# A change to a kernel

A Trainium2 kernel in raw Bass. Each change is traced through the code before it is run; then its result is given, and at the end why.

## The inputs

From the reference program:

~~~python
kernel_name = 'mk_xattn_seq_d2_seqx_r4_0e3ea5'
~~~

The reference program's inputs, by name, type and shape:

~~~text
x: float32 [8, 256, 512]
ctx_2048: float32 [8, 256, 512]
mask_1x1xSxS2_fc1: float32 [1, 1, 256, 256]
mask_Bx1xSxS2_ff1: float32 [8, 1, 256, 256]
L0_xattn_ln1_w: float32 [512]
L0_xattn_ln1_b: float32 [512]
L0_xattn_ln2_w: float32 [512]
L0_xattn_ln2_b: float32 [512]
L0_xattn_maa_x: float32 [512]
L0_xattn_maa_w: float32 [512]
L0_xattn_maa_k: float32 [512]
L0_xattn_maa_v: float32 [512]
L0_xattn_maa_r: float32 [512]
L0_xattn_maa_g: float32 [512]
L0_xattn_maa_w1: float32 [512, 160]
L0_xattn_maa_w2: float32 [5, 32, 512]
L0_xattn_time_decay: float32 [512]
L0_xattn_decay_w1: float32 [512, 64]
L0_xattn_decay_w2: float32 [64, 512]
L0_xattn_faaaa: float32 [32, 16, 1]
L0_xattn_Wr: float32 [512, 512]
L0_xattn_Wk: float32 [512, 512]
L0_xattn_Wv: float32 [512, 512]
L0_xattn_Wg: float32 [512, 512]
L0_xattn_Wo: float32 [512, 512]
L0_xattn_gn_w: float32 [512]
L0_xattn_gn_b: float32 [512]
L0_xattn_fmaa_k: float32 [512]
L0_xattn_fmaa_r: float32 [512]
L0_xattn_fWk: float32 [512, 512]
L0_xattn_fWr: float32 [512, 512]
L0_xattn_fWv: float32 [512, 512]
L1_xattn_ln1_s: float32 [512]
L1_xattn_ln1_b: float32 [512]
L1_xattn_w_qkv: float32 [512, 1536]
L1_xattn_b_qkv: float32 [1536]
L1_xattn_w_ao: float32 [512, 512]
L1_xattn_b_ao: float32 [512]
L1_xattn_ln2_s: float32 [512]
L1_xattn_ln2_b: float32 [512]
L1_xattn_w_q: float32 [512, 512]
L1_xattn_b_q: float32 [512]
L1_xattn_w_kv: float32 [512, 1024]
L1_xattn_b_kv: float32 [1024]
L1_xattn_w_co: float32 [512, 512]
L1_xattn_b_co: float32 [512]
L1_xattn_ln3_s: float32 [512]
L1_xattn_ln3_b: float32 [512]
L1_xattn_w1: float32 [512, 2048]
L1_xattn_b1: float32 [2048]
L1_xattn_w2: float32 [2048, 512]
L1_xattn_b2: float32 [512]
~~~

## The kernel

This version passes the check below. Parts that the changes do not touch are left out, as marked.

~~~python
from contextlib import ExitStack
import concourse.bass as bass
from concourse import mybir
F32 = mybir.dt.float32
F32R = mybir.dt.float32r
ALU = mybir.AluOpType
ACT = mybir.ActivationFunctionType
P = 128
B = 8
L = 256
C = 512
CT = C // P
TT = L // P
S = 16
# ... lines 15 to 19 left out
DD = 64
FF = 4 * C
# ... lines 22 to 27 stand in the diff
TIME_VECS = ["ln1_w", "ln1_b", "maa_x", "time_decay", "faaaa", "gn_w", "gn_b"]
MIXES = ["maa_w", "maa_k", "maa_v", "maa_r", "maa_g"]
CHAN_VECS = ["ln2_w", "ln2_b", "fmaa_k", "fmaa_r"]
class Count:
    def __init__(self, sem, per, ahead=0):
        self.sem, self.per, self.ahead = sem, per, ahead
    def at(self, n, k):
        return (n + self.ahead) * self.per + k
    def all(self, n):
        return (n + self.ahead + 1) * self.per
def counter(held, nc, phase):
    def make(name, per, ahead=0):
# ... lines 40 to 46 left out
def grant(eng, counts):
    for c in counts:
        if c.ahead:
            eng.sem_inc(c.sem, c.ahead * c.per)
# ... lines 51 to 53 left out
        for par in range(2):
# ... lines 55 to 61 left out
        for par in (1, 0):
# ... lines 63 to 69 left out
        for par in (1, 0):
# ... lines 71 to 75 left out
class LayerNorm:
    def __init__(self, ctx, nc, name, sem, x, x_loaded, turned, turned_free, out, out_free, scale, shift, ident, half,
                 passed, parts=1, slots=CT):
        sb = lambda tile, shape: ctx.enter_context(nc.sbuf_tensor(f"{name}_ln_{tile}", shape, F32))
        self.nc, self.x, self.x_loaded, self.passed = nc, x, x_loaded, passed
        self.turned, self.turned_free, self.out, self.out_free = turned, turned_free, out, out_free
        self.scale, self.shift, self.ident, self.half = scale, shift, ident, half
        self.stats = sb("stats", [P, TT, 6])
# ... lines 84 to 95 stand in the diff
        self.out_done = sem("ln_out_done", parts)
    def vector_moments(self, dve, n, par, with_eps=True):
        dve.wait_ge(self.x_loaded.sem, self.x_loaded.all(n))
        for t in range(TT):
            r = dve.bn_stats(self.stats[:, t, :], self.x[par][:, t, :])
        r.then_inc(self.stats_done.sem, 1)
        dve.wait_ge(self.stats_done.sem, self.stats_done.all(n))
        dve.sem_inc(self.passed.sem, 1)
        for t in range(TT):
            r = dve.bn_aggr(self.moments[:, t, :], self.stats[:, t, :])
        r.then_inc(self.moments_done.sem, 1)
        if not with_eps:
            return
        dve.wait_ge(self.moments_done.sem, self.moments_done.all(n))
        dve.tensor_scalar(self.var[:, :], self.moments[:, :, 1], EPS, None, ALU.add).then_inc(self.var_done.sem, 1)
    def gpsimd_rstd(self, pool, n):
        pool.wait_ge(self.var_done.sem, self.var_done.all(n))
        pool.tensor_tensor(self.rstd[:, :], self.var[:, :], self.half[:, 0:TT], ALU.pow).then_inc(self.rstd_done.sem, 1)
    def scalar_std(self, act, n, eps):
        act.wait_ge(self.moments_done.sem, self.moments_done.all(n))
        act.activation(self.rstd[:, :], self.moments[:, :, 1], ACT.Sqrt, bias=eps).then_inc(self.std_done.sem, 1)
# ... lines 117 to 122 stand in the diff
        for t in range(TT):
            r = dve.tensor_scalar(self.normed[:, t, :], self.x[par][:, t, :], self.moments[:, t, 0:1],
                                  self.rstd[:, t:t + 1], ALU.subtract, ALU.mult)
        r.then_inc(self.normed_done.sem, 1)
    def channels(self, part):
        return range(part * CT // self.parts, (part + 1) * CT // self.parts)
    def tensor_turn(self, pe, n, part=0):
        pe.wait_ge(self.normed_done.sem, self.normed_done.all(n))
        self.turned_free(pe, n, part)
        for t in range(TT):
            for c in self.channels(part):
                r = pe.transpose(self.turned[:, c % self.slots, t * P:(t + 1) * P],
                                 self.normed[:, t, c * P:(c + 1) * P], self.ident)
        r.then_inc(self.turned_done.sem, 1)
    def scalar_out(self, act, n, part=0, before=None):
        act.wait_ge(self.turned_done.sem, self.turned_done.at(n, part + 1))
# ... lines 139 to 142 left out
        for c in self.channels(part):
            r = act.activation(self.out(c), self.turned[:, c % self.slots, :], ACT.Identity,
                               bias=self.shift[:, c:c + 1], scale=self.scale[:, c:c + 1])
# ... lines 146 to 155 left out
    def tile(self, i):
        return self.stage[i % self.STAGES][:, :].rearrange("p (c l) -> p c l", l=self.chunks[i][3])
# ... lines 158 to 172 left out
def time_mix(nc, held, x_in, x_out, first_state, v_rows, weights):
    with ExitStack() as ctx:
        def sb(name, shape):
            return ctx.enter_context(nc.sbuf_tensor(f"tm_{name}", shape, F32))
        sem = counter(held, nc, "tm")
        w_proj = {f: sb(f"w_{f}", [P, CT, C]) for f in "vkrgo"}
# ... lines 179 to 182 left out
        w_dec1 = sb("w_dec1", [P, CT, DD])
        w_dec2 = sb("w_dec2", [DD, C])
        vecs = sb("vecs", [P, len(TIME_VECS), CT])
        fixed = sb("fixed", [P, 2, P])
        pick = sb("pick", [P, TQ, QR])
        w_sums = sb("w_sums", [P, CT, C // TQ])
# ... lines 189 to 195 stand in the diff
        unused = sb("unused", [P, 1])
        vec = {name: vecs[:, i, :] for i, name in enumerate(TIME_VECS)}
        ident, head_ones = fixed[:, 0, :], fixed[:, 1, :]
        x = [sb(f"x{i}", [P, TT, C]) for i in range(2)]
# ... lines 200 to 206 stand in the diff
        kT = [sb(f"kT{i}", [P, CT, L + 1]) for i in range(2)]
        vT = sb("vT", [P, CT, L + 1])
# ... lines 209 to 211 left out
        rkf = sb("rkf", [P, CT, L])
        now = [sb(f"now{i}", [P, CT, L]) for i in range(2)]
# ... lines 214 to 220 stand in the diff
        ps_mix, ps_proj, ps_y = bank
        ps_turn = ctx.enter_context(nc.psum_tensor("tm_ps_turn", [P, 2, L], F32))
# ... lines 223 to 228 left out
        res_loaded = sem("res_loaded", 16)
        s0_loaded = sem("s0_loaded", 16)
        v_stored = sem("v_stored", 16 * TQ, 1)
        unit_loaded = [sem(f"unit{r}_loaded", 16 * UNITS // RING) for r in range(RING)]
        x_stored = sem("x_stored", 16, 1)
        consts_done = sem("consts_done", 0)
# ... lines 235 to 238 left out
        mix_acted = sem("mix_acted", 1)
        mix_ps = sem("mix_ps", 5, 1)
        mix_scaled = sem("mix_scaled", 5, 1)
        mix_added = sem("mix_added", 5, 1)
        dec_hidden = sem("dec_hidden", 1)
        dec_acted = sem("dec_acted", 1)
        proj_ps = sem("proj_ps", 5, 1)
        proj_out = sem("proj_out", 5, 1)
        wide_done = sem("wide_done", CT, 1)
# ... lines 248 to 250 left out
        now_done = sem("now_done", 2, 1)
        now_read = sem("now_read", CT, 2)
        kv_done = sem("kv_done", UNITS, 1)
        scanned = sem("scanned", UNITS, 1)
# ... lines 255 to 259 left out
        s0_used = sem("s0_used", UNITS, 2)
        read_out = sem("read_out", UNITS, 2)
        unit_summed = sem("unit_summed", UNITS, 1)
        y_copied = sem("y_copied", 1, 1)
        y_squared = sem("y_squared", 1)
# ... lines 265 to 270 stand in the diff
        yg_done = sem("yg_done", 1, 2)
        out_ps = sem("out_ps", 1)
# ... lines 273 to 278 stand in the diff
        def xa_free(eng, n):
            eng.wait_ge(mix_added.sem, mix_added.all(n - 1))
        ln = LayerNorm(ctx, nc, "tm", sem, x, x_loaded, ps_turn, turn_free, lambda c: xa[:, c, 1:L + 1], xa_free,
# ... lines 282 to 287 stand in the diff
        def _(sp):
            grant(sp, [x_stored, v_stored])
# ... lines 290 to 293 left out
            def load_x(n, par):
                sp.wait_ge(ln.stats_done.sem, ln.stats_done.all(n - 1))
                sp.sem_inc(passed.sem, 1)
                sp.wait_ge(ln.normed_done.sem, ln.normed_done.all(n - 2))
# ... lines 298 to 300 left out
            def load_s0(n, par):
                sp.wait_ge(s0_used.sem, s0_used.all(n - 2))
# ... lines 303 to 312 left out
            def load_unit(n, par, u):
                sp.wait_ge(unit_summed.sem, unit_summed.at(n, u + 1 - RING))
                c, h = u // 2, u % 2
                rows = v_rows[par].rearrange("(h s) l -> h (s l)", s=S)
# ... lines 317 to 355 left out
        def _(dve):
            dve.memset(half[:, :], -0.5).then_inc(consts_done.sem, 1)
            dve.memset(eps[:, :], EPS).then_inc(consts_done.sem, 1)
            dve.memset(kT[0][:, :, 0:1], 0.0).then_inc(consts_done.sem, 1)
# ... lines 360 to 367 stand in the diff
                for c in range(CT):
                    r = dve.tensor_scalar(w_mix1_prev[:, c, :], w_mix1[:, c, :], vec["maa_x"][:, c:c + 1], None, ALU.mult)
                r.then_inc(w_mix_scaled.sem, 1)
                for c in range(CT):
                    r = dve.tensor_scalar(head_bonus[:, c, :], head_ones, vec["faaaa"][:, c:c + 1], None, ALU.mult)
# ... lines 373 to 376 left out
            def shifts(n):
                dve.wait_ge(ln.out_done.sem, ln.out_done.all(n))
                dve.wait_ge(mix_scaled.sem, mix_scaled.all(n - 1))
                dve.tensor_tensor(shift[:, :, :], xa[:, :, 0:L], xa[:, :, 1:L + 1], ALU.subtract)\
                   .then_inc(shift_done.sem, 1)
            def mix(n, j):
# ... lines 383 to 396 stand in the diff
                dve.scalar_tensor_tensor(gT[par][:, :, :], gT[par][:, :, :], 1.0, g_half[:, :, :], ALU.add, ALU.mult)\
                   .then_inc(g_done.sem, 1)
            def rkf_part(n, par):
                dve.wait_ge(proj_out.sem, proj_out.at(n, R))
                dve.wait_ge(now_ps.sem, now_ps.all(n - 1))
                dve.tensor_tensor(rkf[:, :, :], kT[par][:, :, 1:L + 1], rT[par][:, :, :], ALU.mult)\
                   .then_inc(rkf_done.sem, 1)
            def now_part(n, par, i):
                dve.wait_ge(now_ps.sem, now_ps.at(n, i + 1))
                dve.wait_ge(now_read.sem, now_read.all(n - 2))
                dve.tensor_tensor(now[par][:, 2 * i:2 * i + 2, :], ps_turn[:, :, :], vT[:, 2 * i:2 * i + 2, 1:L + 1], ALU.mult)\
                   .then_inc(now_done.sem, 1)
            def centre_wv():
                dve.wait_ge(wv_in.sem, 16)
                dve.tensor_reduce(w_sums[:, :, :], w_proj["v"][:, :, :].rearrange("p k (g r) -> p k g r", r=TQ),
                                  mybir.AxisListType.X, ALU.add).then_inc(wv_summed.sem, 1)
# ... lines 413 to 440 left out
            def unit_read(n, par, u):
                c = u // 2
                buf = unit[u % RING]
                dve.wait_ge(scanned.sem, scanned.at(n, u + 1))
                dve.tensor_tensor(buf[:, :, :], buf[:, :, :],
                                  rT[par][:, c, :].unsqueeze(1).broadcast_to([P, UW, L]), ALU.mult)\
                   .then_inc(read_out.sem, 1)
            def norm_rstd(n):
                dve.wait_ge(std_done.sem, std_done.all(n))
                dve.reciprocal(head_rstd[:, :], head_rstd[:, :]).then_inc(rstd_done.sem, 1)
            def norm_apply(n, i):
                dve.wait_ge(rstd_ps.sem, rstd_ps.at(n, i + 1))
                dve.tensor_tensor(y_sb[:, 2 * i:2 * i + 2, :], y_sb[:, 2 * i:2 * i + 2, :], ps_turn[:, :, :], ALU.mult)\
                   .then_inc(y_normed.sem, 1)
            def gate(n, par):
# ... lines 456 to 486 stand in the diff
                        if 1 <= u < 6:
                            mix(n + 1, u - 1)
                            add(n + 1, u - 1)
                        if u == 3:
                            centre_s0(n + 1, 1 - par)
                        if u == 6:
                            rkf_part(n + 1, 1 - par)
                        if u == 7:
                            now_part(n + 1, 1 - par, 0)
                    if second_next:
# ... lines 497 to 505 stand in the diff
                        if u == 2:
                            norm_rstd(n - 1)
                        if u == 3:
                            norm_apply(n - 1, 0)
                        if u == 4:
                            norm_apply(n - 1, 1)
# ... lines 512 to 517 stand in the diff
                    norm_apply(n, i)
                gate(n, n % 2)
# ... lines 520 to 526 stand in the diff
                pool.wait_ge(unit_loaded[u % RING].sem, unit_loaded[u % RING].at(n, 16 * (u // RING + 1)))
                if u == 0:
                    pool.wait_ge(proj_out.sem, proj_out.at(n, K))
                    pool.wait_ge(s0_centred.sem, s0_centred.all(n))
                    pool.wait_ge(read_out.sem, read_out.at(n - 1, UNITS - 1))
                else:
                    pool.wait_ge(read_out.sem, read_out.at(n, u - 1))
                pool.tensor_tensor(buf[:, :, 1:L], buf[:, :, 1:L],
                                   kT[par][:, c, 1:L].unsqueeze(1).broadcast_to([P, UW, L - 1]), ALU.mult)\
                    .then_inc(kv_done.sem, 1)
                pool.tensor_copy(buf[:, :, 0:1], s0[par][:, c, h * UW:(h + 1) * UW].unsqueeze(2))\
                    .then_inc(s0_used.sem, 1)
# ... lines 539 to 541 left out
                if next_batch:
                    unit_kv(n + 1, 1 - par, 0)
# ... lines 544 to 551 stand in the diff
                act.wait_ge(mix_hidden.sem, mix_hidden.all(n))
                act.wait_ge(mix_ps.sem, mix_ps.all(n - 1))
# ... lines 554 to 556 left out
                r.then_inc(mix_acted.sem, 1)
            def v_out(n, par):
                act.wait_ge(proj_ps.sem, proj_ps.at(n, V))
                act.wait_ge(now_done.sem, now_done.all(n - 1))
                act.wait_ge(v_stored.sem, v_stored.all(n - 1))
                act.wait_ge(read_out.sem, read_out.all(n - 2))
                act.activation(vT[:, :, 1:L + 1], ps_proj[:, :, :], ACT.Copy).then_inc(proj_out.sem, 1)
            def k_out(n, par):
                act.wait_ge(proj_ps.sem, proj_ps.at(n, K))
                act.activation(kT[par][:, :, 1:L + 1], ps_proj[:, :, :], ACT.Copy).then_inc(proj_out.sem, 1)
# ... lines 567 to 578 left out
            def widen(n, c):
                act.wait_ge(proj_out.sem, proj_out.at(n, W))
                act.wait_ge(scanned.sem, scanned.at(n, 2 * c))
                act.activation(wide[:, :, 1:L], decay_e[:, c, 0:L - 1].unsqueeze(1).broadcast_to([P, 2, L - 1]),
                               ACT.Exp, scale=-1.0).then_inc(wide_done.sem, 1)
            def g_out(n, par):
                act.wait_ge(proj_ps.sem, proj_ps.at(n, G))
                act.wait_ge(yg_done.sem, yg_done.all(n - 2))
                act.wait_ge(g_done.sem, g_done.all(n - 1))
                act.activation(gT[par][:, :, :], ps_proj[:, :, :], ACT.Tanh, scale=0.5)
                act.activation(g_half[:, :, :], ps_proj[:, :, :], ACT.Copy, scale=0.5).then_inc(proj_out.sem, 1)
            def y_out(n):
                act.wait_ge(now_read.sem, now_read.all(n))
                act.wait_ge(yg_done.sem, yg_done.all(n - 1))
                act.activation(y_sb[:, :, :], ps_y[:, :, :], ACT.Copy).then_inc(y_copied.sem, 1)
            def y_square(n):
                act.wait_ge(y_copied.sem, y_copied.all(n))
                act.wait_ge(x_added.sem, x_added.all(n - 1))
# ... lines 597 to 608 stand in the diff
                act.dma_start(x_out[n, :, :].rearrange("(t p) c -> p t c", p=P), res[:, :, :])\
                   .then_inc(x_stored.sem, 16)
            def norm_scale(n):
                act.wait_ge(y_normed.sem, y_normed.all(n))
                for c in range(CT):
                    r = act.activation(y_sb[:, c, :], y_sb[:, c, :], ACT.Identity,
                                       bias=vec["gn_b"][:, c:c + 1], scale=vec["gn_w"][:, c:c + 1])
                r.then_inc(y_scaled.sem, 1)
            def turned_out(n, part):
# ... lines 618 to 636 stand in the diff
                if next_batch:
                    mix_tanh(n + 1)
                widen(n, 1)
                if prev_batch:
# ... lines 641 to 646 stand in the diff
                if next_batch:
                    k_out(n + 1, 1 - par)
                if prev_batch:
# ... lines 650 to 674 stand in the diff
            over_four_stages(act, start, step, finish)
        @block.tensor
# ... lines 677 to 685 stand in the diff
                                  start=c == 0, stop=False)
                        r = pe.matmul(ps_turn[0:hi - lo, slot, :], w_mix1_prev[:, c, lo:hi], xa[:, c, 0:L],
                                      start=False, stop=c == CT - 1)
                r.then_inc(mix_hidden.sem, 1)
            def mixer(n, j):
                if j == 0:
                    pe.wait_ge(mix_acted.sem, mix_acted.all(n))
                    pe.wait_ge(mix_scaled.sem, mix_scaled.all(n - 1))
                    pe.wait_ge(x_added.sem, x_added.all(n - 3))
                else:
                    pe.wait_ge(mix_scaled.sem, mix_scaled.at(n, j))
                f = MIXES.index(ORDER[j])
                rows = slice(f % 2 * 64, f % 2 * 64 + 64)
# ... lines 699 to 702 left out
            def project(n, j, f):
                pe.wait_ge(mix_added.sem, mix_added.at(n, j + 1))
# ... lines 705 to 718 stand in the diff
                pe.wait_ge(dec_acted.sem, dec_acted.all(n))
                for c in range(CT):
                    r = pe.matmul(ps_proj[:, c, :], w_dec2[:, c * P:(c + 1) * P], dec_act[:, :],
                                  start=True, stop=True)
                r.then_inc(proj_ps.sem, 1)
            def now_part(n, i, turned):
                if i == 0:
# ... lines 726 to 731 stand in the diff
                    r = pe.matmul(ps_turn[:, c, :], head_bonus[:, 2 * i + c, :], rkf[:, 2 * i + c, :], start=True, stop=True)
                r.then_inc(now_ps.sem, 1)
            def unit_part(n, par, u):
                c, h = u // 2, u % 2
                if u == 0:
                    pe.wait_ge(y_copied.sem, y_copied.all(n - 1))
                pe.wait_ge(read_out.sem, read_out.at(n, u + 1))
                for s in range(UW):
                    j, quad = s % TQ, (h * UW + s) // TQ
                    r = pe.matmul(ps_y[j * QR:(j + 1) * QR, c, :], pick[:, quad, :], unit[u % RING][:, s, :],
# ... lines 742 to 748 stand in the diff
                if later == 2:
                    pe.wait_ge(mix_acted.sem, mix_acted.all(n + 2))
# ... lines 751 to 783 stand in the diff
                project(0, 0, "v")
                mixer(0, 2)
                pe.wait_ge(proj_in.sem, 16 * 4)
                project(0, 1, "k")
                mixer(0, 3)
                decay_hidden(0)
# ... lines 790 to 814 stand in the diff
                        if u == 3:
                            project(n + 1, 1, "k")
# ... lines 817 to 819 left out
                        if u == 5:
                            project(n + 1, 3, "r")
                        if u == 7:
# ... lines 823 to 841 stand in the diff
        def sb(name, shape, dtype=F32):
            return ctx.enter_context(nc.sbuf_tensor(f"cm_{name}", shape, dtype))
        def parts(name, shape):
            return [sb(f"{name}_{part}", shape, F32R) for part in ("hi", "lo")]
        sem = counter(held, nc, "cm")
# ... lines 847 to 856 left out
        shift = sb("shift", [P, CT, L])
        mixed = {f: sb(f"x{f}", [P, CT, L]) for f in "kr"}
# ... lines 859 to 864 left out
        res = sb("res", [P, TT, C])
        ps_turn = ctx.enter_context(nc.psum_tensor("cm_ps_turn", [P, CT, L], F32))
# ... lines 867 to 872 left out
        consts_done = sem("consts_done", 0)
        x_loaded = sem("x_loaded", 16)
        res_loaded = sem("res_loaded", 16)
# ... lines 876 to 889 left out
        x_added = sem("x_added", 1, 1)
        ln = LayerNorm(ctx, nc, "cm", sem, x, x_loaded, ps_turn,
                       lambda eng, n, _: eng.wait_ge(mixed_done["r"].sem, mixed_done["r"].all(n - 1)),
                       lambda c: xc[:, c, 1:L + 1],
                       lambda eng, n: eng.wait_ge(mixed_done["r"].sem, mixed_done["r"].all(n - 1)),
                       vec["ln2_w"], vec["ln2_b"], fixed[:, 0, :], half, passed)
        ln.normed_done.ahead = 2
# ... lines 897 to 927 left out
        def _(dve):
# ... lines 929 to 935 left out
            def mix(n):
                dve.wait_ge(ln.out_done.sem, ln.out_done.all(n))
                dve.tensor_tensor(shift[:, :, :], xc[:, :, 0:L], xc[:, :, 1:L + 1], ALU.subtract)\
                   .then_inc(shift_done.sem, 1)
                dve.wait_ge(shift_done.sem, shift_done.all(n))
                for f in "kr":
                    dve.wait_ge(mixed_split[f].sem, mixed_split[f].all(n - 1))
                    for c in range(CT):
                        r = dve.scalar_tensor_tensor(mixed[f][:, c, :], shift[:, c, :], vec["fmaa_" + f][:, c:c + 1],
                                                     xc[:, c, 1:L + 1], ALU.mult, ALU.add)
                    r.then_inc(mixed_done[f].sem, 1)
# ... lines 947 to 1072 left out
def attention(nc, held, name, x_in, x_out, source, mask, weights, cross):
    with ExitStack() as ctx:
        def sb(tile, shape, dtype=F32):
            return ctx.enter_context(nc.sbuf_tensor(f"{name}_{tile}", shape, dtype))
        def ps(tile):
            return ctx.enter_context(nc.psum_tensor(f"{name}_ps_{tile}", [P, TT, L], F32))
        def parts(tile, shape):
            return [sb(f"{tile}_{part}", shape, F32R) for part in ("hi", "lo")]
        sem = counter(held, nc, name)
        PAIRS = NH // 2
        GROUPS = NH // HC
        LIVE = 4
# ... lines 1085 to 1092 left out
        ident = fixed[:, 0, :]
# ... lines 1094 to 1113 left out
        res = sb("res", [P, TT, C])
        ps_dense = [ps(f"dense{i}") for i in range(2)]
        ps_score = [ps(f"score{i}") for i in range(2)]
        ps_turn = [ps(f"turn{i}") for i in range(2)]
        ps_mixed = [ps(f"mixed{i}") for i in range(2)]
        rows = [p[:, :, :].rearrange("p t l -> p (t l)") for p in ps_dense]
# ... lines 1120 to 1125 left out
        consts_done = sem("consts_done", 0)
# ... lines 1127 to 1130 left out
        res_loaded = sem("res_loaded", 16)
# ... lines 1132 to 1161 left out
        out_ps = sem("out_ps", 2, 1)
        x_added = sem("x_added", 2, 2)
        ln = LayerNorm(ctx, nc, name, sem, x, x_loaded, None, None, None, None,
                       ln_s, ln_b, ident, half, passed, parts=2)
        ln.normed_done.ahead = 2
# ... lines 1167 to 1389 left out
        def _(act):
# ... lines 1391 to 1403 left out
            def ln_out(n, part):
# ... lines 1405 to 1407 left out
                for i in range(2):
                    c = 2 * part + i
                    r = act.activation(lnT[:, c, :], ps_mixed[1][:, i, :], ACT.Identity,
                                       bias=ln_b[:, c:c + 1], scale=ln_s[:, c:c + 1])
# ... lines 1412 to 1424 left out
            def exps(n, par, h):
# ... lines 1426 to 1429 left out
                for t in range(TT):
                    r = act.activation(prob[h % LIVE][:, t, :], low[h % LIVE][:, t, :], ACT.Exp,
                                       bias=low_min[h % LIVE][:, t:t + 1], scale=-1.0,
# ... lines 1433 to 1511 left out
        def _(pe):
# ... lines 1513 to 1525 left out
            def project(ready, w_parts, a_parts, bank, part):
                for i in range(2):
                    m = 2 * part + i
                    for c in range(CT):
                        r = split_product(pe, ps_dense[bank][:, i, :], [w[:, c, m * P:(m + 1) * P] for w in w_parts],
                                          [a[:, c, :] for a in a_parts], c == 0, c == CT - 1)
                r.then_inc(ready.sem, 1)
# ... lines 1533 to 1558 left out
            def mix(n, par, g, next_batch):
                pe.wait_ge(probT_done.sem, probT_done.at(n, HC * (g + 1)))
                if g == 0:
                    pe.wait_ge(v_out.sem, v_out.all(n))
                if g == 1 and next_batch:
                    pe.wait_ge(lnT_done.sem, lnT_done.all(n + 1))
                if g < 2:
                    pe.wait_ge(mixed_done.sem, mixed_done.at(n - 1, g + 1))
                else:
                    pe.wait_ge(raw_done.sem, raw_done.at(n, g - 1))
                for k in range(TT):
                    for j in range(HC):
                        h = HC * g + j
                        r = pe.matmul(ps_mixed[g % 2][j * HD:(j + 1) * HD, g // 2, :], v[par][:, k, h * HD:(h + 1) * HD],
                                      probT[h % TURNED][:, k, :], start=k == 0, stop=k == TT - 1)
                r.then_inc(mixed_ps.sem, 1)
# ... lines 1575 to 1659 left out
def mlp(nc, held, x_in, x_out, weights):
    GROUPS = FF // C
    CHUNKS = 2 * GROUPS
    with ExitStack() as ctx:
        def sb(name, shape, dtype=F32):
            return ctx.enter_context(nc.sbuf_tensor(f"ff_{name}", shape, dtype))
        sem = counter(held, nc, "ff")
# ... lines 1667 to 1683 left out
        ps_turn = ctx.enter_context(nc.psum_tensor("ff_ps_turn", [P, CT, L], F32))
# ... lines 1685 to 1690 left out
        consts_done = sem("consts_done", 0)
# ... lines 1692 to 1705 left out
        out_ps = sem("out_ps", GROUPS, 1)
        x_added = sem("x_added", 1, 1)
        ln = LayerNorm(ctx, nc, "ff", sem, x, x_loaded, ps_turn,
                       lambda eng, n, _: eng.wait_ge(ln_out().sem, ln_out().all(n - 1)),
                       lambda c: lnT[:, c, :],
                       lambda eng, n: eng.wait_ge(ln_done.sem, ln_done.all(n - 1)),
                       vecs[:, 0, :], vecs[:, 1, :], fixed[:, 0, :], half, passed)
        ln.out_done.ahead = 1
# ... lines 1714 to 1841 left out
        def _(act):
# ... lines 1843 to 1849 left out
            def pre_copy(n, g):
                act.wait_ge(hid_ps.sem, hid_ps.at(n, g + 1))
                act.wait_ge(gelu_done.sem, gelu_done.at(n, g - 1))
                for c in range(CT):
                    r = act.activation(pre[g % 2][:, c, :], ps_hid[g % 2][:, c, :], ACT.Identity,
                                       bias=b1[:, g * CT + c:g * CT + c + 1])
# ... lines 1856 to 1883 left out
        def _(pe):
            grant(pe, [ln.turned_done, hid_ps, out_ps])
            pe.wait_ge(first_in.sem, 16 * 3)
            def hidden(n, g):
                if g == 0:
                    pe.wait_ge(ln_done.sem, ln_done.all(n))
                pe.wait_ge(pre_done.sem, pre_done.at(n, g - 1))
                for m in range(CT):
                    cols = slice((g * CT + m) * P, (g * CT + m + 1) * P)
                    for c in range(CT):
                        r = split_product(pe, ps_hid[g % 2][:, m, :], [w[:, c, cols] for w in w1],
                                          [a[:, c, :] for a in lnT_parts], c == 0, c == CT - 1)
                r.then_inc(hid_ps.sem, 1)
            def output(n, g):
                if g == 0:
                    pe.wait_ge(x_added.sem, x_added.all(n - 1))
                pe.wait_ge(hid_done.sem, hid_done.at(n, g + 1))
                for k in range(CT):
                    for t in range(TT):
                        r = split_product(pe, ps_out[:, t, :], [a[g % 2][:, k, t * P:(t + 1) * P] for a in hid],
                                          [w[:, g * CT + k, :] for w in w2], g == 0 and k == 0,
                                          g == GROUPS - 1 and k == CT - 1)
                r.then_inc(out_ps.sem, 1)
# ... lines 1907 to 1950 left out
def fixed_matrices():
# ... lines 1952 to 1955 left out
    fixed = np.stack([np.eye(P, dtype=np.float32), head_ones], axis=1)
    q = np.arange(QR)
    pick = np.stack([(k[:, None] // S == q[None, :] // TQ) & (q[None, :] % TQ == r) for r in range(TQ)],
                    axis=1).astype(np.float32)
# ... lines 1960 to 1966 stand in the diff
    a = {k: np.asarray(v) for k, v in inputs.items()}
    def rows(w):
        return np.ascontiguousarray(w.reshape(-1, P, w.shape[1]).transpose(1, 0, 2))
# ... lines 1970 to 1990 left out
    for p, w, b, ln in (("sa", a[u + "w_qkv"], a[u + "b_qkv"], "ln1"),
                        ("ca", np.concatenate([a[u + "w_q"], a[u + "w_kv"]], axis=1),
                         np.concatenate([a[u + "b_q"], a[u + "b_kv"]]), "ln2")):
# ... lines 1994 to 2004 left out
def kernel(**inputs):
# ... lines 2006 to 2015 left out
    v_rows = [nc.dram_tensor(f"v_rows{i}", (C, L), F32, kind="Internal").ap() for i in range(2)]
# ... lines 2017 to 2019 left out
~~~

## The check

Each version is built for the chip and then run in the instruction-level simulator with its race detector on. The run must end, and the outputs must be finite and agree with the reference within bounds. A version can fail by a data race, a semaphore race, a deadlock, NaN or inf, wrong values, a read of memory that it has not written, or a refusal by the build. The simulator fills memory that was never written with NaN and refuses most reads of bytes that still belong to an earlier tile.

## Change 1, to the kernel above

~~~diff
--- before.py
+++ after.py
@@ -22,6 +22,7 @@
 EPS = 1e-5
 TQ = 4
 QR = P // TQ
+LQ = L // TQ
 UNITS = 8
 UW = S // 2
 RING = 4
@@ -84,12 +85,14 @@
         self.moments = sb("moments", [P, TT, 2])
         self.var = sb("var", [P, TT])
         self.rstd = sb("rstd", [P, TT])
+        self.offset = sb("offset", [P, TT])
         self.normed = sb("normed", [P, TT, C])
         self.stats_done = sem("ln_stats_done", 1, 1)
         self.moments_done = sem("ln_moments_done", 1)
         self.var_done = sem("ln_var_done", 1)
         self.std_done = sem("ln_std_done", 1)
         self.rstd_done = sem("ln_rstd_done", 1)
+        self.offset_done = sem("ln_offset_done", 1)
         self.normed_done = sem("ln_normed_done", 1)
         self.parts, self.slots = parts, slots
         self.turned_done = sem("ln_turned_done", parts, 1)
@@ -117,6 +120,17 @@
     def vector_rstd(self, dve, n):
         dve.wait_ge(self.std_done.sem, self.std_done.all(n))
         dve.reciprocal(self.rstd[:, :], self.rstd[:, :]).then_inc(self.rstd_done.sem, 1)
+    def vector_offset(self, dve, n):
+        dve.wait_ge(self.rstd_done.sem, self.rstd_done.all(n))
+        dve.scalar_tensor_tensor(self.offset[:, :], self.moments[:, :, 0], -1.0, self.rstd[:, :], ALU.mult, ALU.mult)\
+           .then_inc(self.offset_done.sem, 1)
+    def scalar_normalise(self, act, n, par):
+        act.wait_ge(self.offset_done.sem, self.offset_done.all(n))
+        act.wait_ge(self.turned_done.sem, self.turned_done.all(n - 1))
+        for t in range(TT):
+            r = act.activation(self.normed[:, t, :], self.x[par][:, t, :], ACT.Identity,
+                               bias=self.offset[:, t:t + 1], scale=self.rstd[:, t:t + 1])
+        r.then_inc(self.normed_done.sem, 1)
     def vector_normalise(self, dve, n, par):
         dve.wait_ge(self.rstd_done.sem, self.rstd_done.all(n))
         dve.wait_ge(self.turned_done.sem, self.turned_done.all(n - 1))
@@ -189,7 +203,7 @@
         w_means = sb("w_means", [P, CT, C // S])
         s0_sums = sb("s0_sums", [P, CT])
         head_sum = sb("head_sum", [P, CT, C // S])
-        head_out = sb("head_out", [C // S, CT, P])
+        head_out = sb("head_out", [P, CT, P])
         prev = sb("prev", [P, B, CT])
         half = sb("half", [P, TT])
         eps = sb("eps", [P, 1])
@@ -200,7 +214,7 @@
         res = sb("res", [P, TT, C])
         xa = sb("xa", [P, CT, L + 1])
         shift = sb("shift", [P, CT, L])
-        mixed = [sb(f"mixed{i}", [P, CT, L]) for i in range(2)]
+        mixed = [sb(f"mixed{i}", [P, CT, L]) for i in range(3)]
         mix_act = sb("mix_act", [P, 3, L])
         dec_act = sb("dec_act", [DD, L])
         decay_e = sb("decay_e", [P, CT, L])
@@ -214,7 +228,8 @@
         s0 = [sb(f"s0_{i}", [P, CT, S]) for i in range(2)]
         unit = [sb(f"unit{i}", [P, UW, L]) for i in range(RING)]
         y_sb = sb("y_sb", [P, CT, L])
-        head_rstd = sb("head_rstd", [C // S, L])
+        head_rstd = sb("head_rstd", [P, LQ])
+        rstd_quarters = sb("rstd_quarters", [P, TQ, LQ])
         yg = sb("yg", [P, CT, L])
         y_sq = yg
         bank = [ctx.enter_context(nc.psum_tensor(f"tm_ps{i}", [P, CT, L], F32)) for i in range(3)]
@@ -265,6 +280,7 @@
         var_ps = sem("var_ps", 1)
         std_done = sem("std_done", 1, 2)
         rstd_done = sem("rstd_done", 1)
+        rstd_placed = sem("rstd_placed", 1)
         rstd_ps = sem("rstd_ps", 2)
         y_normed = sem("y_normed", 2, 3)
         y_scaled = sem("y_scaled", 1)
@@ -273,6 +289,7 @@
         x_added = sem("x_added", 1, 3)
         def turn_free(eng, n, part):
             if part == 0:
+                eng.wait_ge(now_done.sem, now_done.all(n - 2))
                 eng.wait_ge(y_normed.sem, y_normed.all(n - 3))
             else:
                 eng.wait_ge(ln.out_done.sem, ln.out_done.at(n, 1))
@@ -282,6 +299,7 @@
                        vec["ln1_w"], vec["ln1_b"], ident, half, passed, parts=2, slots=2)
         ORDER = ["maa_v", "maa_k", "maa_w", "maa_r", "maa_g"]
         V, K, W, R, G = range(1, 6)
+        SLOT = [0, 1, 0, 1, 2]
         ln.normed_done.ahead = 2
         block = ctx.enter_context(nc.Block())
         @block.sync
@@ -360,8 +378,9 @@
             dve.memset(kT[1][:, :, 0:1], 0.0).then_inc(consts_done.sem, 1)
             dve.memset(vT[:, :, 0:1], 0.0).then_inc(consts_done.sem, 1)
             dve.memset(wide[:, :, 0:1], 0.0).then_inc(consts_done.sem, 1)
+            dve.memset(rstd_quarters[:, :, :], 0.0).then_inc(consts_done.sem, 1)
             dve.memset(mix_act[:, :, :], 1.0).then_inc(consts_done.sem, 1)
-            grant(dve, [ln.stats_done, ln.normed_done, mix_scaled, mix_added, kv_done, scanned, s0_used, read_out, now_done,
+            grant(dve, [ln.stats_done, mix_scaled, mix_added, kv_done, scanned, s0_used, read_out, now_done,
                         g_done, yg_done, y_normed])
             def scale_weights():
                 dve.wait_ge(first_in.sem, 16 * 5)
@@ -383,14 +402,16 @@
                 dve.wait_ge(mix_ps.sem, mix_ps.at(n, j + 1))
                 if j == 0:
                     dve.wait_ge(shift_done.sem, shift_done.all(n))
+                    dve.wait_ge(proj_ps.sem, proj_ps.at(n - 1, R))
+                elif j == 4:
                     dve.wait_ge(proj_ps.sem, proj_ps.all(n - 1))
-                if j >= 2:
+                elif j >= 2:
                     dve.wait_ge(proj_ps.sem, proj_ps.at(n, j - 1))
-                dve.tensor_tensor(mixed[j % 2][:, :, :], ps_mix[:, :, :], shift[:, :, :], ALU.mult)\
+                dve.tensor_tensor(mixed[SLOT[j]][:, :, :], ps_mix[:, :, :], shift[:, :, :], ALU.mult)\
                    .then_inc(mix_scaled.sem, 1)
             def add(n, j):
                 dve.wait_ge(mix_scaled.sem, mix_scaled.at(n, j + 1))
-                dve.tensor_tensor(mixed[j % 2][:, :, :], mixed[j % 2][:, :, :], xa[:, :, 1:L + 1], ALU.add)\
+                dve.tensor_tensor(mixed[SLOT[j]][:, :, :], mixed[SLOT[j]][:, :, :], xa[:, :, 1:L + 1], ALU.add)\
                    .then_inc(mix_added.sem, 1)
             def silu(n, par):
                 dve.wait_ge(proj_out.sem, proj_out.at(n, G))
@@ -456,31 +477,31 @@
                 dve.wait_ge(y_scaled.sem, y_scaled.all(n))
                 dve.wait_ge(g_done.sem, g_done.all(n))
                 dve.tensor_tensor(yg[:, :, :], y_sb[:, :, :], gT[par][:, :, :], ALU.mult).then_inc(yg_done.sem, 1)
+            def norm_input(n):
+                ln.vector_rstd(dve, n)
+                ln.vector_offset(dve, n)
             def start():
                 ln.vector_moments(dve, 0, 0, with_eps=False)
                 scale_weights()
-                ln.vector_rstd(dve, 0)
-                ln.vector_normalise(dve, 0, 0)
+                norm_input(0)
                 shifts(0)
                 centre_wv()
                 centre_s0(0, 0)
-                ln.vector_moments(dve, 1, 1, with_eps=False)
                 mix(0, 0)
                 add(0, 0)
-                ln.vector_rstd(dve, 1)
-                ln.vector_normalise(dve, 1, 1)
-                for j in range(1, 5):
+                mix(0, 1)
+                add(0, 1)
+                ln.vector_moments(dve, 1, 1, with_eps=False)
+                for j in range(2, 5):
                     mix(0, j)
                     add(0, j)
+                norm_input(1)
             def step(n, par, prev_batch, next_batch, second_next):
                 for u in range(UNITS):
-                    if u == 0 and prev_batch:
-                        now_part(n, par, 1)
                     unit_scan(n, u)
-                    if u == 0 and not prev_batch:
-                        rkf_part(n, par)
-                        for i in range(2):
-                            now_part(n, par, i)
+                    if not prev_batch:
+                        if u == 1:
+                            rkf_part(n, par)
                     if next_batch:
                         if u == 0:
                             shifts(n + 1)
@@ -497,9 +518,9 @@
                         if u == 1:
                             ln.vector_moments(dve, n + 2, par, with_eps=False)
                         if u == 4:
-                            ln.vector_rstd(dve, n + 2)
-                        if u == 5:
-                            ln.vector_normalise(dve, n + 2, par)
+                            norm_input(n + 2)
+                    if not prev_batch and u in (1, 2):
+                        now_part(n, par, u - 1)
                     if u == 6:
                         silu(n, par)
                     if prev_batch:
@@ -512,6 +533,8 @@
                         if u == 5:
                             gate(n - 1, 1 - par)
                     unit_read(n, par, u)
+                    if u == 7 and next_batch:
+                        now_part(n + 1, 1 - par, 1)
             def finish(n):
                 norm_rstd(n)
                 for i in range(2):
@@ -520,7 +543,7 @@
             over_four_stages(dve, start, step, finish)
         @block.gpsimd
         def _(pool):
-            pool.wait_ge(consts_done.sem, 7)
+            pool.wait_ge(consts_done.sem, 8)
             def unit_kv(n, par, u):
                 c, h = u // 2, u % 2
                 buf = unit[u % RING]
@@ -544,8 +567,8 @@
             over_four_stages(pool, lambda: unit_kv(0, 0, 0), step, lambda n: None)
         @block.scalar
         def _(act):
-            grant(act, [proj_out, std_done, y_copied, wide_done, x_added])
-            act.wait_ge(consts_done.sem, 7)
+            grant(act, [proj_out, std_done, y_copied, wide_done, x_added, ln.normed_done])
+            act.wait_ge(consts_done.sem, 8)
             act.activation(unused[:, :], eps[:, :], ACT.Sqrt)
             act.wait_ge(first_in.sem, 16 * 5)
             def mix_tanh(n):
@@ -597,12 +620,18 @@
                 act.activation(y_sq[:, :, :], y_sb[:, :, :], ACT.Square).then_inc(y_squared.sem, 1)
             def norm_std(n):
                 act.wait_ge(var_ps.sem, var_ps.all(n))
-                act.activation(head_rstd[:, :], ps_turn[0:C // S, 0, :], ACT.Sqrt, bias=eps[0:C // S, 0:1])\
+                act.activation(head_rstd[:, :], ps_turn[:, 0, 0:LQ], ACT.Sqrt, bias=eps[:, 0:1])\
                    .then_inc(std_done.sem, 1)
             def result_out(n):
                 act.wait_ge(out_ps.sem, out_ps.all(n))
                 act.activation(res[:, :, :], ps_mix[:, :, :].rearrange("p (t a) l -> p t (a l)", t=TT), ACT.Copy)\
                    .then_inc(x_added.sem, 1)
+            def place_rstd(n):
+                act.wait_ge(rstd_done.sem, rstd_done.all(n))
+                for q in range(TQ):
+                    rows = slice(q * QR, (q + 1) * QR)
+                    r = act.activation(rstd_quarters[rows, q, :], head_rstd[rows, :], ACT.Copy)
+                r.then_inc(rstd_placed.sem, 1)
             def store(n):
                 act.wait_ge(x_added.sem, x_added.all(n))
                 act.sem_inc(passed.sem, 1)
@@ -618,19 +647,20 @@
                 ln.scalar_out(act, n, part, before=None if part else (xa, prev))
             def start():
                 ln.scalar_std(act, 0, eps[:, 0:1])
+                ln.scalar_normalise(act, 0, 0)
                 for part in range(2):
                     turned_out(0, part)
-                ln.scalar_std(act, 1, eps[:, 0:1])
                 mix_tanh(0)
                 v_out(0, 0)
                 k_out(0, 0)
                 decay_tanh(0)
                 decay(0)
                 widen(0, 0)
+                ln.scalar_std(act, 1, eps[:, 0:1])
+                ln.scalar_normalise(act, 1, 1)
                 r_out(0, 0)
-                turned_out(1, 0)
-                g_out(0, 0)
-                turned_out(1, 1)
+                for part in range(2):
+                    turned_out(1, part)
             def step(n, par, prev_batch, next_batch, second_next):
                 if prev_batch:
                     y_square(n - 1)
@@ -641,6 +671,9 @@
                     norm_std(n - 1)
                 if second_next:
                     ln.scalar_std(act, n + 2, eps[:, 0:1])
+                g_out(n, par)
+                if prev_batch:
+                    place_rstd(n - 1)
                 if next_batch:
                     v_out(n + 1, 1 - par)
                 widen(n, 2)
@@ -650,25 +683,26 @@
                     norm_scale(n - 1)
                 if next_batch:
                     decay_tanh(n + 1)
-                    widen(n, 3)
+                if second_next:
+                    ln.scalar_normalise(act, n + 2, par)
+                widen(n, 3)
+                if next_batch:
                     decay(n + 1)
                     r_out(n + 1, 1 - par)
-                else:
-                    widen(n, 3)
                 if second_next:
                     for part in range(2):
                         turned_out(n + 2, part)
+                if next_batch:
+                    widen(n + 1, 0)
                 if prev_batch:
                     result_out(n - 1)
-                if next_batch:
-                    widen(n + 1, 0)
-                    g_out(n + 1, 1 - par)
                 y_out(n)
                 if prev_batch:
                     store(n - 1)
             def finish(n):
                 y_square(n)
                 norm_std(n)
+                place_rstd(n)
                 norm_scale(n)
                 result_out(n)
                 store(n)
@@ -677,9 +711,10 @@
         def _(pe):
             grant(pe, [ln.turned_done, proj_ps, now_ps, now_read, unit_summed, mix_ps])
             pe.wait_ge(first_in.sem, 16 * 5)
-            def hidden(n):
+            def hidden(n, later):
                 pe.wait_ge(ln.out_done.sem, ln.out_done.all(n))
-                pe.wait_ge(now_done.sem, now_done.all(n - 1))
+                if later:
+                    pe.wait_ge(now_done.sem, now_done.all(n - 1))
                 for slot, lo, hi in ((0, 0, P), (1, P, P + DM)):
                     for c in range(CT):
                         pe.matmul(ps_turn[0:hi - lo, slot, :], w_mix1[:, c, lo:hi], xa[:, c, 1:L + 1],
@@ -705,14 +740,14 @@
                 pe.wait_ge(proj_out.sem, proj_out.at(n, j))
                 for m in range(CT):
                     for c in range(CT):
-                        r = pe.matmul(ps_proj[:, m, :], w_proj[f][:, c, m * P:(m + 1) * P], mixed[j % 2][:, c, :],
+                        r = pe.matmul(ps_proj[:, m, :], w_proj[f][:, c, m * P:(m + 1) * P], mixed[SLOT[j]][:, c, :],
                                       start=c == 0, stop=c == CT - 1)
                 r.then_inc(proj_ps.sem, 1)
             def decay_hidden(n):
                 pe.wait_ge(mix_added.sem, mix_added.at(n, W))
                 pe.wait_ge(proj_out.sem, proj_out.at(n, K))
                 for c in range(CT):
-                    r = pe.matmul(ps_proj[0:DD, 0, :], w_dec1[:, c, :], mixed[0][:, c, :],
+                    r = pe.matmul(ps_proj[0:DD, 0, :], w_dec1[:, c, :], mixed[SLOT[2]][:, c, :],
                                   start=c == 0, stop=c == CT - 1)
                 r.then_inc(dec_hidden.sem, 1)
             def decay_out(n):
@@ -726,6 +761,8 @@
                     pe.wait_ge(rkf_done.sem, rkf_done.all(n))
                     if turned:
                         pe.wait_ge(ln.out_done.sem, ln.out_done.all(n + 1))
+                    if turned == "mixed":
+                        pe.wait_ge(mix_acted.sem, mix_acted.all(n + 1))
                 else:
                     pe.wait_ge(now_done.sem, now_done.at(n, 1))
                 for c in range(2):
@@ -742,7 +779,7 @@
                                   start=quad == 0, stop=False)
                 r.then_inc(unit_summed.sem, 1)
                 if h == 1:
-                    pe.wait_ge(now_done.sem, now_done.at(n, u // 4 + 1))
+                    pe.wait_ge(now_done.sem, now_done.at(n, c // 2 + 1))
                     pe.matmul(ps_y[:, c, :], ident, now[par][:, c, :], start=False, stop=True).then_inc(now_read.sem, 1)
             def variance(n, later):
                 pe.wait_ge(y_squared.sem, y_squared.all(n))
@@ -751,33 +788,35 @@
                 else:
                     pe.wait_ge(now_done.sem, now_done.all(n + later))
                 for c in range(CT):
-                    r = pe.matmul(ps_turn[0:C // S, 0, :], head_sum[:, c, :], y_sq[:, c, :],
-                                  start=c == 0, stop=c == CT - 1)
+                    for q in range(TQ):
+                        r = pe.matmul(ps_turn[q * QR:(q + 1) * QR, 0, 0:LQ], head_sum[:, c, :],
+                                      y_sq[:, c, q * LQ:(q + 1) * LQ], start=c == 0, stop=c == CT - 1)
                 r.then_inc(var_ps.sem, 1)
             def spread_rstd(n, i):
                 if i == 0:
-                    pe.wait_ge(rstd_done.sem, rstd_done.all(n))
+                    pe.wait_ge(rstd_placed.sem, rstd_placed.all(n))
                 else:
                     pe.wait_ge(y_normed.sem, y_normed.at(n, 1))
                 for c in range(2):
-                    r = pe.matmul(ps_turn[:, c, :], head_out[:, 2 * i + c, :], head_rstd[:, :], start=True, stop=True)
+                    r = pe.matmul(ps_turn[:, c, :], head_out[:, 2 * i + c, :], rstd_quarters[:, :, :], start=True, stop=True)
                 r.then_inc(rstd_ps.sem, 1)
-            def output(n, later):
-                pe.wait_ge(yg_done.sem, yg_done.all(n))
-                pe.wait_ge(res_loaded.sem, res_loaded.all(n))
-                pe.wait_ge(mix_scaled.sem, mix_scaled.all(n + later))
+            def output(n, later, t):
+                if t == 0:
+                    pe.wait_ge(yg_done.sem, yg_done.all(n))
+                    pe.wait_ge(res_loaded.sem, res_loaded.all(n))
+                    pe.wait_ge(mix_scaled.sem, mix_scaled.all(n + later))
                 out = ps_mix[:, :, :].rearrange("p (t a) l -> p t (a l)", t=TT)
-                for t in range(TT):
-                    for c in range(CT):
-                        pe.matmul(out[:, t, :], yg[:, c, t * P:(t + 1) * P], w_proj["o"][:, c, :],
-                                  start=c == 0, stop=False)
-                    r = pe.matmul(out[:, t, :], ident, res[:, t, :], start=False, stop=True)
-                r.then_inc(out_ps.sem, 1)
+                for c in range(CT):
+                    pe.matmul(out[:, t, :], yg[:, c, t * P:(t + 1) * P], w_proj["o"][:, c, :],
+                              start=c == 0, stop=False)
+                r = pe.matmul(out[:, t, :], ident, res[:, t, :], start=False, stop=True)
+                if t == TT - 1:
+                    r.then_inc(out_ps.sem, 1)
             def start():
                 for part in range(2):
                     ln.tensor_turn(pe, 0, part)
                 pe.wait_ge(weights_ready.sem, 2)
-                hidden(0)
+                hidden(0, False)
                 mixer(0, 0)
                 mixer(0, 1)
                 pe.wait_ge(wv_centred.sem, 1)
@@ -790,25 +829,26 @@
                 decay_out(0)
                 mixer(0, 4)
                 project(0, 3, "r")
+                for part in range(2):
+                    ln.tensor_turn(pe, 1, part)
                 pe.wait_ge(weights_in.sem, 16 * 5)
-                ln.tensor_turn(pe, 1, 0)
-                project(0, 4, "g")
-                ln.tensor_turn(pe, 1, 1)
             def step(n, par, prev_batch, next_batch, second_next):
                 for u in range(UNITS):
-                    if u == 0 and not prev_batch:
-                        for i in range(2):
-                            now_part(n, i, True)
                     if next_batch:
                         if u == 0:
-                            hidden(n + 1)
+                            hidden(n + 1, prev_batch)
                         if 1 <= u < 6:
                             mixer(n + 1, u - 1)
-                    if prev_batch:
-                        if u == 1:
+                    if u == 1:
+                        if prev_batch:
                             variance(n - 1, 2 if next_batch else 1)
-                        if u in (3, 4):
-                            spread_rstd(n - 1, u - 3)
+                        if not prev_batch:
+                            now_part(n, 0, "mixed")
+                        project(n, 4, "g")
+                    if not prev_batch and u == 2:
+                        now_part(n, 1, "mixed")
+                    if prev_batch and u in (3, 4):
+                        spread_rstd(n - 1, u - 3)
                     if next_batch:
                         if u == 2:
                             project(n + 1, 0, "v")
@@ -823,19 +863,19 @@
                             now_part(n + 1, 0, second_next)
                     if second_next and u == 6:
                         ln.tensor_turn(pe, n + 2, 0)
-                    if prev_batch and u == 6:
-                        output(n - 1, 2 if next_batch else 1)
+                    if prev_batch and u in (6, 7):
+                        output(n - 1, 2 if next_batch else 1, u - 6)
                     if second_next and u == 6:
                         ln.tensor_turn(pe, n + 2, 1)
                     if next_batch and u == 7:
-                        project(n + 1, 4, "g")
                         now_part(n + 1, 1, second_next)
                     unit_part(n, par, u)
             def finish(n):
                 variance(n, 0)
                 for i in range(2):
                     spread_rstd(n, i)
-                output(n, 0)
+                for t in range(TT):
+                    output(n, 0, t)
             over_four_stages(pe, start, step, finish)
 def channel_mix(nc, held, x_in, x_out, weights):
     with ExitStack() as ctx:
@@ -1960,7 +2000,7 @@
     head_sum = np.zeros((P, CT, C // S), np.float32)
     for c in range(CT):
         head_sum[k, c, c * HT + turned_head] = 1.0 / S
-    head_out = np.ascontiguousarray((head_sum > 0).astype(np.float32).transpose(2, 1, 0))
+    head_out = np.tile((head_sum > 0).astype(np.float32).transpose(2, 1, 0), (TQ, 1, 1))
     return {"fixed": fixed, "pick": pick, "head_sum": head_sum, "head_out": head_out}
 def layouts(inputs):
     import numpy as np
~~~

### Trace

1. Hunks in order.
- `LQ = 64`; LayerNorm gains `offset`, `offset_done`, `vector_offset` and `scalar_normalise`.
- `head_out` becomes 128 partitions; `mixed` gets a third buffer; `head_rstd` becomes [P,64]; `rstd_quarters` [P,4,64] and `rstd_placed` are new.
- `turn_free` gains a `now_done` wait; `SLOT = [0,1,0,1,2]`; `consts_done` goes from 7 to 8; the grant of `ln.normed_done` moves to ScalarE.
- `mix`, `add`, `project` and `decay_hidden` use `SLOT`.
- VectorE, ScalarE and TensorE schedules move: normalise to ScalarE, `g_out(n)` and `project(n, 4, "g")` into step n, `now_part` to other units, `output` split in t.
- `variance`, `norm_std` and `spread_rstd` work in quarters over `ps_turn`; `head_out` is tiled four times.

2. Constants. The memsets are half, eps, kT0, kT1, vT, wide, rstd_quarters, mix_act: eight, matching both `wait_ge(consts_done.sem, 8)`. TensorE reads `rstd_quarters` only behind `rstd_placed`, whose ScalarE writer has passed that wait, so the zeros are ordered.

3. Normalise arithmetic. `offset = moments * -1.0 * rstd`, then Identity with scale `rstd` and bias `offset` gives (x - mean)·rstd. Both pointers are [P,1] SBUF operands, legal for ScalarE. `rstd` is read behind `rstd_done`, and `offset` behind `offset_done`. x was waited on by VectorE in `vector_moments`, and that order reaches ScalarE through `offset_done`.

4. Can `offset` or `rstd` be overwritten under a ScalarE read? `scalar_std(n+2)` follows `scalar_normalise(n+1)` on ScalarE, and between them `turned_out(n+1)` waits for `turned_done`, which TensorE raises behind `normed_done`; VectorE writes both tensors for n+2 only after `std_done` of n+2. `bn_aggr` of n+2 follows `vector_offset` of n+1 on VectorE, with the wait for `stats_done` of n+2, raised by a later VectorE instruction than `vector_offset`, between them, and `std_done` of n+1 has been waited on. `normed` is protected by `turned_done.all(n - 1)`, and x by `normed_done.all(n - 2)` in `load_x`. The grant of 2 now precedes ScalarE's own increments: batch 0 gives 3, which is `all(0)`.

5. `mixed` slots. Slot 0 holds j=0 then j=2; slot 1 holds j=1 then j=3; slot 2 holds j=4. `mix(n,0)` waits for `proj_ps.at(n-1, 4)`, which covers the previous j=2 and j=3 readers. j=2 waits for `at(n,1)`, j=3 for `at(n,2)`, j=4 for `all(n-1)`. `decay_hidden` reads `mixed[SLOT[2]]`, slot 0, before the third increment. Does the late g projection lose its input? It reads slot 2, and `mix(n+1,4)` waits for its fifth increment.

6. Order of projections. TensorE issues v,k,w,r for n+1 in step n and g(n+1) at u=1 of the next step. ScalarE's `g_out(n)` comes before `v_out(n+1)`, and r before both, so the `proj_out` counts remain v,k,w,r,g. `project(n+1,0,"v")` waits for `proj_out.at(n+1,0)`, that is g of n; so ps_proj is never rewritten early. `silu(n)` at u=6 waits for G of n, after `g_out`.

7. Start, by hand. VectorE: moments 0, `norm_input(0)` after `scalar_std(0)`; ScalarE normalises, TensorE turns, `shifts(0)`. mix/add 0 and 1, moments 1, mixes 2 to 4, `norm_input(1)`. ScalarE reaches `scalar_std(1)` after `widen(0,0)`; moments 1 does not need it. `mix(0,4)` needs `mixer(0,4)`, which needs `decay_out(0)` and so `decay_tanh(0)`, issued before `scalar_std(1)`. `r_out(0)` now stands behind `scalar_normalise(1)`; nothing in mixes 2 to 4 waits for it. No cycle. `tensor_turn(1)` overwrites the hidden results, but `mixer(0,0)` on the same queue has already waited `mix_acted.all(0)`.

8. Step 0. u=0: `hidden(1, False)`; omitting the `now_done` wait is right, as `now_part(0)` comes later. u=1: `mixer(1,0)`, `now_part(0,0,"mixed")` waiting for `rkf_done`, `out_done` and `mix_acted.all(1)`, so the tanh has consumed ps_turn. VectorE does `rkf_part(0)`, mix, moments 2, then `now_part(0,0)`, before `unit_read(0,1)`. TensorE's `unit_part(0,1)` wants `now_done` 1, which is available. u=2: second halves on both sides, ordered by `now_done.at(0,1)`. `v_out(1)` waits for `now_done.all(0)`, set without it. At u=6 the turn of batch 2 waits for `now_done.all(0)` through the new line in `turn_free`.

9. Middle step, n=3. `hidden(4, True)` waits for `now_done.all(3)`, completed by VectorE's `now_part(3,.,1)` at the end of step 2. `variance(2, 2)` waits for `mix_acted.all(4)`. `norm_std(2)` then `g_out(3)`, then `place_rstd(2)` needing `norm_rstd` at VectorE u=2. VectorE u=2 needs `widen(3,1)`, issued earlier. VectorE u=4 needs `widen(3,2)`, behind `v_out(4)`, whose projection is TensorE u=2. `scalar_normalise(5)` needs `norm_input(5)` at u=4, and `widen(3,3)` behind it is needed only at u=6. Turns at u=6 wait for `now_done.all(3)` and `y_normed.all(2)`. u=7: both `now_part(4)` halves alternate through `now_ps` and `now_done`; VectorE's second half follows `unit_read(3,7)`, on which TensorE's second half does not depend. `widen(4,0)` before `result_out(2)` needs `unit_scan(3,7)`, which does not need `result_out`.

10. Last step, n=7. `project(7,4,"g")` still runs at u=1; `variance(6,1)` waits for `now_done.all(7)`. In step 6 `now_part(7,0,False)` has no turn to wait for; `rkf_done` follows `norm_apply` on VectorE, so ps_turn is free. `finish` places rstd before the spread.

11. Quarter variance. Outputs `ps_turn[q*32:(q+1)*32, 0, 0:64]`, M=32, four quadrants. Four groups are open at once in one bank; the Trainium skill's PSUM page says a first matmul clears bits per bank and written quadrant, so they are independent. All 128 partitions and 64 columns read by `norm_std` are written.

12. Spread. Row q*32+h holds rstd for head h, nonzero only in quarter q; tiled `head_out` sums to rstd[h, q*64+l]. K=128 matches. The moving operand is [P,4,64], contiguous 256 columns, against [P,256]; the printed lines do not show whether the builder compares shapes beyond the count. It is a legal access pattern. `place_rstd` starts at 0,32,64,96, and rewrites `rstd_quarters` only after `norm_scale` of the earlier batch waited `y_normed.all`, behind the spread.

13. Split output. t=0 at u=6, t=1 at u=7; each t fills its own 2 KiB bank of ps_mix; no mixer falls between (u 1 to 5). Only t=1 increments `out_ps`. The next `mixer` j=0 waits for `x_added`.

14. `now_done.at(n, c // 2 + 1)` equals `u // 4 + 1` for u=1,3,5,7: 1,1,2,2. Unchanged.

15. Space grows by about 4.3 KiB per partition, and two semaphores are added in this phase; the totals lie in lines left out, as does SP's load order.

16. Forecast: nothing found fails. The riskiest new access is ps_turn's turn for n+2 over now-products, closed by `eng.wait_ge(now_done.sem, now_done.all(n - 2))`. Residual doubt: space, and the builder's shape check on the spread. A pass is expected.

Verdict before the run: it passes the check (chance of passing: 82 in 100).

### Result

The version passed the check. It also gave the right result on a Trainium2 chip.

## Why change 1 passed

A near version failed with a data race:

~~~text
PsumBankConflict: PSUM bank conflict (core 0): PE WRITE(tm_ps_turn) and the earlier PE WRITE(tm_ps_turn) both use PSUM bank 6, partitions 0-31, and nothing orders them: the earlier instruction is PE instruction #402 and engine PE is only synchronized with PE instructions through #373. PSUM collision: two Tensor Engine matmuls from different row tiles (stationary operands at SBUF partitions 0 and 32, tiling mode 32x128) write the same PSUM bank quadrant (partitions 0-127 and 0-127) without ordering. The PE array runs different row tiles of one tiling mode concurrently; on trn2 this is NRT error 1004 (PSUM_COLLISION) at 4 or more fp32 columns per matmul and silently wrong sums at 1-2 columns.
[cut]
~~~

From that version to this one (the hunks that bear on the fault; 4 others are left out):

~~~diff
--- before.py
+++ after.py
@@ -230,4 +230,5 @@
         y_sb = sb("y_sb", [P, CT, L])
         head_rstd = sb("head_rstd", [P, LQ])
+        rstd_quarters = sb("rstd_quarters", [P, TQ, LQ])
         yg = sb("yg", [P, CT, L])
         y_sq = yg
@@ -280,4 +281,5 @@
         std_done = sem("std_done", 1, 2)
         rstd_done = sem("rstd_done", 1)
+        rstd_placed = sem("rstd_placed", 1)
         rstd_ps = sem("rstd_ps", 2)
         y_normed = sem("y_normed", 2, 3)
@@ -377,4 +379,5 @@
             dve.memset(vT[:, :, 0:1], 0.0).then_inc(consts_done.sem, 1)
             dve.memset(wide[:, :, 0:1], 0.0).then_inc(consts_done.sem, 1)
+            dve.memset(rstd_quarters[:, :, :], 0.0).then_inc(consts_done.sem, 1)
             dve.memset(mix_act[:, :, :], 1.0).then_inc(consts_done.sem, 1)
             grant(dve, [ln.stats_done, mix_scaled, mix_added, kv_done, scanned, s0_used, read_out, now_done,
@@ -624,4 +627,10 @@
                 act.activation(res[:, :, :], ps_mix[:, :, :].rearrange("p (t a) l -> p t (a l)", t=TT), ACT.Copy)\
                    .then_inc(x_added.sem, 1)
+            def place_rstd(n):
+                act.wait_ge(rstd_done.sem, rstd_done.all(n))
+                for q in range(TQ):
+                    rows = slice(q * QR, (q + 1) * QR)
+                    r = act.activation(rstd_quarters[rows, q, :], head_rstd[rows, :], ACT.Copy)
+                r.then_inc(rstd_placed.sem, 1)
             def store(n):
                 act.wait_ge(x_added.sem, x_added.all(n))
@@ -783,11 +795,9 @@
             def spread_rstd(n, i):
                 if i == 0:
-                    pe.wait_ge(rstd_done.sem, rstd_done.all(n))
+                    pe.wait_ge(rstd_placed.sem, rstd_placed.all(n))
                 else:
                     pe.wait_ge(y_normed.sem, y_normed.at(n, 1))
                 for c in range(2):
-                    for q in range(TQ):
-                        r = pe.matmul(ps_turn[:, c, q * LQ:(q + 1) * LQ], head_out[q * QR:(q + 1) * QR, 2 * i + c, :],
-                                      head_rstd[q * QR:(q + 1) * QR, :], start=True, stop=True)
+                    r = pe.matmul(ps_turn[:, c, :], head_out[:, 2 * i + c, :], rstd_quarters[:, :, :], start=True, stop=True)
                 r.then_inc(rstd_ps.sem, 1)
             def output(n, later, t):
~~~

The riskiest place is the spread of the quartered `head_rstd` back to all heads. Its four quarters sit on partitions 0, 32, 64 and 96, while each output fills columns of one `ps_turn` bank. The near version issued, per `c`, one matmul per quarter, with `head_out[q * QR:(q + 1) * QR, 2 * i + c, :]` as stationary operand and 32 rows of contraction. Those are different row tiles writing the same bank, which is what the message reports: stationary operands at partitions 0 and 32, mode 32x128, PSUM bank 6. Disjoint columns did not help.

The rule comes from the message and from the Trainium skill's PSUM page: row tiles of one tiling mode may not write one bank × quadrant together, and software must order them.

This version keeps it with `head_out[:, 2 * i + c, :], rstd_quarters[:, :, :]`: one matmul with 128 rows of contraction, hence no 32-row tiles. The value stays right because `rstd_quarters` is zeroed once, `place_rstd` fills only `rstd_quarters[rows, q, :]`, and `head_out` is tiled four times, so other quarters add zero. `rstd_placed` orders the fill before the read.

`variance` also writes 32-row pieces, but those are output slices with full 128-row stationary operands, so they are column tiles in different quadrants.

The trace in hindsight. The forecast was right. Step 12 decided it: zeros in the other quarters, `K=128 matches`, and the order through `place_rstd`. It checked the sum, but did not ask about row tiles, the hazard that the full-height contraction removes. Step 11 cleared the quarter writes of `variance` by quadrant, which holds. The space growth in step 15 recounts to 8 + 4096 - 768 + 1024 = 4360 bytes, so "about 4.3 KiB" stands. The pass settles the doubts on space, on the [P,4,64] moving operand, and on load order. Steps 12 and 15 left those open, step 15 because of left-out lines.

To carry over. When a matmul is split over 32-partition slices of its contraction, check whether the slices write one PSUM bank: disjoint columns do not separate row tiles. A single full-height contraction over a zero-filled operand avoids them, if the zeros and the fill are ordered before the read.
